# Down projection of the expert layer written token-major straight into PSUM without the final transposes, with cross-attention, residual and router steps re-timed around it

A Trainium2 kernel in raw Bass, reviewed for correctness before it was run.

## The reference

~~~python
import numpy as np
import jax
import jax.numpy as jnp
def _softmax(x, axis=-1):
    return jax.nn.softmax(x, axis=axis)
def _gelu(x):
    return jax.nn.gelu(x, approximate=True)
def _silu(x):
    return jax.nn.silu(x)
def _sigmoid(x):
    return jax.nn.sigmoid(x)
def _layernorm(x, axis=-1, eps=1e-05):
    m = jnp.mean(x, axis=axis, keepdims=True)
    v = jnp.var(x, axis=axis, keepdims=True)
    return (x - m) / jnp.sqrt(v + eps)
def _scatter_add(tgt, idx, src, axis=0):
    return tgt.at[idx].add(src)
def _segment_sum(src, seg, n):
    return jax.ops.segment_sum(src, seg, n)
kernel_name = 'mk_decoder_preln_d1_seqx_r8_e9571b'
def setup_inputs(seed: int=0):
    np.random.seed(seed)
    _w = jnp.asarray
    def _rec_inputs():
        import jax
        import jax.numpy as jnp
        _rk = jax.random.key(seed)
        x = -0.0003929 + 0.9999 * jax.random.normal(jax.random.fold_in(_rk, 1), (16, 64, 128), jnp.float32)
        _lenS = 64 - jax.random.randint(jax.random.fold_in(_rk, 7), (16,), 0, max(1, 64 // 4) + 1, jnp.int32)
        _lenS2 = 64 - jax.random.randint(jax.random.fold_in(_rk, 8), (16,), 0, max(1, 64 // 4) + 1, jnp.int32)
        _ctx_768P = jax.random.normal(jax.random.fold_in(_rk, 11), (16, 16, 96), jnp.float32)
        _ctx_768c = jax.random.dirichlet(jax.random.fold_in(_rk, 511), 0.3 * jnp.ones((16,), jnp.float32), (16, 64))
        _ctx_768t = jnp.einsum('bsk,bkd->bsd', _ctx_768c, _ctx_768P)
        _ctx_768t = _ctx_768t * jax.lax.rsqrt(jnp.mean(jnp.square(_ctx_768t)) + 1e-12) * 0.953939
        ctx_768 = 2.09791e-05 + 1.00001 * (_ctx_768t + 0.3 * jax.random.normal(jax.random.fold_in(_rk, 611), (16, 64, 96), jnp.float32))
        return (x, ctx_768)
    x, ctx_768 = _rec_inputs()
    def _L0_attn_setup():
        import jax, jax.numpy as jnp
        import numpy as np
        HIDDEN = 128
        HEADS = 16
        HEAD_DIM = HIDDEN // HEADS
        ROPE_BASE = 10000.0
        def _rope_cos_sin(seq_len, dim):
            inv_freq = 1.0 / ROPE_BASE ** (jnp.arange(0, dim, 2, dtype=jnp.float32) / dim)
            t = jnp.arange(seq_len, dtype=jnp.float32)
            freqs = jnp.einsum('i,j->ij', t, inv_freq)
            emb = jnp.concatenate([freqs, freqs], axis=-1)
            return (jnp.cos(emb), jnp.sin(emb))
        def _apply_rope(x, cos, sin):
            x1, x2 = (x[..., 0::2], x[..., 1::2])
            c = cos[..., :x1.shape[-1]]
            s = sin[..., :x1.shape[-1]]
            return jnp.concatenate([x1 * c - x2 * s, x1 * s + x2 * c], axis=-1)
        key = jax.random.key(seed)
        ks = jax.random.split(key, 9)
        B, S = (4, 256)
        lim = 1.0 / np.sqrt(HIDDEN)
        def lin(kw, kb):
            W = jax.random.uniform(kw, (HIDDEN, HIDDEN), jnp.float32, -lim, lim)
            b = jax.random.uniform(kb, (HIDDEN,), jnp.float32, -lim, lim)
            return (W, b)
        Wq, bq = lin(ks[0], ks[1])
        Wk, bk = lin(ks[2], ks[3])
        Wv, bv = lin(ks[4], ks[5])
        Wo, bo = lin(ks[6], ks[7])
        x = jax.random.normal(ks[8], (B, S, HIDDEN), jnp.float32)
        return {'x': x, 'Wq': Wq, 'bq': bq, 'Wk': Wk, 'bk': bk, 'Wv': Wv, 'bv': bv, 'Wo': Wo, 'bo': bo}
    _L0_attn_all = _L0_attn_setup()
    _L0_attn_in = {k: v for k, v in _L0_attn_all.items() if k in ('Wq', 'bq', 'Wk', 'bk', 'Wv', 'bv', 'Wo', 'bo')}
    del _L0_attn_all
    def _L0_xattn_setup():
        import jax, jax.numpy as jnp
        import numpy as np
        HEADS = 8
        DIM_HEAD = 64
        QUERY_DIM = 128
        CONTEXT_DIM = 96
        INNER = HEADS * DIM_HEAD
        key = jax.random.key(seed)
        ks = jax.random.split(key, 7)
        B, Sq, Skv = (4, 512, 128)
        x = jax.random.normal(ks[0], (B, Sq, QUERY_DIM), dtype=jnp.float32)
        context = jax.random.normal(ks[1], (B, Skv, CONTEXT_DIM), dtype=jnp.float32)
        Wq = jax.random.normal(ks[2], (QUERY_DIM, INNER), dtype=jnp.float32) * QUERY_DIM ** (-0.5)
        Wk = jax.random.normal(ks[3], (CONTEXT_DIM, INNER), dtype=jnp.float32) * CONTEXT_DIM ** (-0.5)
        Wv = jax.random.normal(ks[4], (CONTEXT_DIM, INNER), dtype=jnp.float32) * CONTEXT_DIM ** (-0.5)
        Wo = jax.random.normal(ks[5], (INNER, QUERY_DIM), dtype=jnp.float32) * INNER ** (-0.5)
        bo = jax.random.normal(ks[6], (QUERY_DIM,), dtype=jnp.float32) * 0.01
        return {'x': x, 'context': context, 'Wq': Wq, 'Wk': Wk, 'Wv': Wv, 'Wo': Wo, 'bo': bo}
    _L0_xattn_all = _L0_xattn_setup()
    _L0_xattn_in = {k: v for k, v in _L0_xattn_all.items() if k in ('Wq', 'Wk', 'Wv', 'Wo', 'bo')}
    del _L0_xattn_all
    def _L0_ffn_setup():
        import jax, jax.numpy as jnp
        import numpy as np
        B, L, D = (4, 256, 128)
        E, K, S = (8, 2, 2)
        F = 176
        SCALE = 1.0
        INIT = 0.02
        def _swiglu(x, wg, wu, wd):
            return jax.nn.silu(x @ wg) * (x @ wu) @ wd
        key = jax.random.key(seed)
        ks = jax.random.split(key, 8)
        return {'hidden_states': jax.random.normal(ks[0], (B, L, D), jnp.float32), 'gate_w': jax.random.normal(ks[1], (D, E), jnp.float32) * INIT, 'exp_gate': jax.random.normal(ks[2], (E, D, F), jnp.float32) * INIT, 'exp_up': jax.random.normal(ks[3], (E, D, F), jnp.float32) * INIT, 'exp_down': jax.random.normal(ks[4], (E, F, D), jnp.float32) * INIT, 'sh_gate': jax.random.normal(ks[5], (S, D, F), jnp.float32) * INIT, 'sh_up': jax.random.normal(ks[6], (S, D, F), jnp.float32) * INIT, 'sh_down': jax.random.normal(ks[7], (S, F, D), jnp.float32) * INIT}
    _L0_ffn_all = _L0_ffn_setup()
    _L0_ffn_in = {k: v for k, v in _L0_ffn_all.items() if k in ('gate_w', 'exp_gate', 'exp_up', 'exp_down', 'sh_gate', 'sh_up', 'sh_down')}
    del _L0_ffn_all
    return {'x': x, 'ctx_768': ctx_768, 'L0_attn_Wq': _L0_attn_in['Wq'], 'L0_attn_bq': _L0_attn_in['bq'], 'L0_attn_Wk': _L0_attn_in['Wk'], 'L0_attn_bk': _L0_attn_in['bk'], 'L0_attn_Wv': _L0_attn_in['Wv'], 'L0_attn_bv': _L0_attn_in['bv'], 'L0_attn_Wo': _L0_attn_in['Wo'], 'L0_attn_bo': _L0_attn_in['bo'], 'L0_xattn_Wq': _L0_xattn_in['Wq'], 'L0_xattn_Wk': _L0_xattn_in['Wk'], 'L0_xattn_Wv': _L0_xattn_in['Wv'], 'L0_xattn_Wo': _L0_xattn_in['Wo'], 'L0_xattn_bo': _L0_xattn_in['bo'], 'L0_ffn_gate_w': _L0_ffn_in['gate_w'], 'L0_ffn_exp_gate': _L0_ffn_in['exp_gate'], 'L0_ffn_exp_up': _L0_ffn_in['exp_up'], 'L0_ffn_exp_down': _L0_ffn_in['exp_down'], 'L0_ffn_sh_gate': _L0_ffn_in['sh_gate'], 'L0_ffn_sh_up': _L0_ffn_in['sh_up'], 'L0_ffn_sh_down': _L0_ffn_in['sh_down']}
def reference(x, ctx_768, L0_attn_Wq, L0_attn_bq, L0_attn_Wk, L0_attn_bk, L0_attn_Wv, L0_attn_bv, L0_attn_Wo, L0_attn_bo, L0_xattn_Wq, L0_xattn_Wk, L0_xattn_Wv, L0_xattn_Wo, L0_xattn_bo, L0_ffn_gate_w, L0_ffn_exp_gate, L0_ffn_exp_up, L0_ffn_exp_down, L0_ffn_sh_gate, L0_ffn_sh_up, L0_ffn_sh_down):
    import jax
    import jax.numpy as jnp
    def _L0_attn_ref(x, Wq, bq, Wk, bk, Wv, bv, Wo, bo):
        import jax, jax.numpy as jnp
        import numpy as np
        HIDDEN = 128
        HEADS = 16
        HEAD_DIM = HIDDEN // HEADS
        ROPE_BASE = 10000.0
        def _rope_cos_sin(seq_len, dim):
            inv_freq = 1.0 / ROPE_BASE ** (jnp.arange(0, dim, 2, dtype=jnp.float32) / dim)
            t = jnp.arange(seq_len, dtype=jnp.float32)
            freqs = jnp.einsum('i,j->ij', t, inv_freq)
            emb = jnp.concatenate([freqs, freqs], axis=-1)
            return (jnp.cos(emb), jnp.sin(emb))
        def _apply_rope(x, cos, sin):
            x1, x2 = (x[..., 0::2], x[..., 1::2])
            c = cos[..., :x1.shape[-1]]
            s = sin[..., :x1.shape[-1]]
            return jnp.concatenate([x1 * c - x2 * s, x1 * s + x2 * c], axis=-1)
        B, S, _ = x.shape
        scale = HEAD_DIM ** (-0.5)
        def proj(W, b):
            y = jnp.einsum('bsd,ed->bse', x, W) + b
            return y.reshape(B, S, HEADS, HEAD_DIM).transpose(0, 2, 1, 3)
        q = proj(Wq, bq)
        k = proj(Wk, bk)
        v = proj(Wv, bv)
        cos, sin = _rope_cos_sin(S, HEAD_DIM)
        cos = cos[None, None]
        sin = sin[None, None]
        q = _apply_rope(q, cos, sin) * scale
        k = _apply_rope(k, cos, sin)
        attn = jnp.einsum('bhsd,bhtd->bhst', q, k)
        attn = jax.nn.softmax(attn, axis=-1)
        out = jnp.einsum('bhst,bhtd->bhsd', attn, v)
        out = out.transpose(0, 2, 1, 3).reshape(B, S, HIDDEN)
        return jnp.einsum('bsd,ed->bse', out, Wo) + bo
    def _L0_xattn_ref(x, context, Wq, Wk, Wv, Wo, bo):
        import jax, jax.numpy as jnp
        import numpy as np
        HEADS = 8
        DIM_HEAD = 64
        QUERY_DIM = 128
        CONTEXT_DIM = 96
        INNER = HEADS * DIM_HEAD
        B, Sq, _ = x.shape
        h, d = (HEADS, DIM_HEAD)
        scale = d ** (-0.5)
        q = (x @ Wq).reshape(B, Sq, h, d).transpose(0, 2, 1, 3)
        k = (context @ Wk).reshape(B, -1, h, d).transpose(0, 2, 1, 3)
        v = (context @ Wv).reshape(B, -1, h, d).transpose(0, 2, 1, 3)
        scores = jnp.einsum('bhid,bhjd->bhij', q, k) * scale
        attn = jax.nn.softmax(scores, axis=-1)
        out = jnp.einsum('bhij,bhjd->bhid', attn, v)
        out = out.transpose(0, 2, 1, 3).reshape(B, Sq, h * d)
        return out @ Wo + bo
    def _L0_ffn_ref(hidden_states, gate_w, exp_gate, exp_up, exp_down, sh_gate, sh_up, sh_down):
        import jax, jax.numpy as jnp
        import numpy as np
        B, L, D = (4, 256, 128)
        E, K, S = (8, 2, 2)
        F = 176
        SCALE = 1.0
        INIT = 0.02
        def _swiglu(x, wg, wu, wd):
            return jax.nn.silu(x @ wg) * (x @ wu) @ wd
        Bx, Lx, Dx = hidden_states.shape
        x = hidden_states.reshape(-1, Dx)
        T = x.shape[0]
        shared = jnp.zeros_like(x)
        for i in range(sh_gate.shape[0]):
            shared = shared + _swiglu(x, sh_gate[i], sh_up[i], sh_down[i])
        logits = x @ gate_w
        probs = jax.nn.softmax(logits.astype(jnp.float32), axis=-1)
        w, sel = jax.lax.top_k(probs, K)
        w = w / jnp.sum(w, axis=-1, keepdims=True)
        w = w.astype(hidden_states.dtype)
        Wte = jnp.zeros((T, exp_gate.shape[0]), hidden_states.dtype)
        Wte = Wte.at[jnp.arange(T)[:, None], sel].add(w)
        routed = jnp.zeros_like(x)
        for e in range(exp_gate.shape[0]):
            routed = routed + Wte[:, e:e + 1] * _swiglu(x, exp_gate[e], exp_up[e], exp_down[e])
        out = shared + SCALE * routed
        return out.reshape(Bx, Lx, Dx)
    x = x + _L0_attn_ref(_layernorm(x, axis=-1), L0_attn_Wq, L0_attn_bq, L0_attn_Wk, L0_attn_bk, L0_attn_Wv, L0_attn_bv, L0_attn_Wo, L0_attn_bo)
    x = x + _L0_xattn_ref(_layernorm(x, axis=-1), ctx_768, L0_xattn_Wq, L0_xattn_Wk, L0_xattn_Wv, L0_xattn_Wo, L0_xattn_bo)
    x = x + _L0_ffn_ref(_layernorm(x, axis=-1), L0_ffn_gate_w, L0_ffn_exp_gate, L0_ffn_exp_up, L0_ffn_exp_down, L0_ffn_sh_gate, L0_ffn_sh_up, L0_ffn_sh_down)
    return x
_drawn_inputs = setup_inputs
def setup_inputs(seed=0):
    import zlib
    import numpy as np
    out = dict(_drawn_inputs(seed))
    spreads = {}
    factors = {'L0_attn_Wq': 4.032,
     'L0_attn_bq': 8.0,
     'L0_attn_Wk': 3.958,
     'L0_attn_bk': 8.0,
     'L0_xattn_bo': 6.099,
     'L0_ffn_gate_w': 8.0,
     'L0_ffn_exp_gate': 8.0,
     'L0_ffn_exp_up': 8.0,
     'L0_ffn_exp_down': 8.0,
     'L0_ffn_sh_gate': 6.754,
     'L0_ffn_sh_up': 6.695,
     'L0_ffn_sh_down': 6.7}
    for name, (base, spread) in spreads.items():
        noise = np.random.default_rng([zlib.crc32(name.encode()), seed]).standard_normal(out[name].shape)
        drawn = base * np.exp(spread * noise) if base else spread * noise
        out[name] = jnp.asarray(drawn.astype(out[name].dtype))
    for name, factor in factors.items():
        out[name] = (out[name] * factor).astype(out[name].dtype)
    return out
~~~

## The kernel before

This version passed the check below.

Parts that the change does not touch are left out, as marked.

~~~python
from contextlib import ExitStack
import numpy as np
import concourse.bass as bass
from concourse import mybir
P = 128
B, S, D = 16, 64, 128
T = B * S
NT = T // P
HALF = T // 2
TPH = NT // 2
BPH = B // 2
H1, D1 = 16, 8
G, HG = 4, 4
H2, D2 = 8, 64
HP = H2 // 2
DC = 96
E, F, NSH = 8, 176, 2
FT = (E + NSH) * F
KT = -(-FT // P)
RT = E * F // P
assert RT * P == E * F
EPS = 1e-5
SCALE1, SCALE2 = D1 ** -0.5, D2 ** -0.5
NU1, NU = 16, 24
BLK = 8
WLO = 32
ORDER = list(range(RT, KT)) + list(range(RT)) + list(range(RT)) + list(range(RT, KT))
MISC = (["ln1_0", "q_0", "k_0", "ln1_1", "q_1", "k_1", "v_0", "cv_0", "cv_1", "q_2", "k_2", "v_1",
         "q_3", "k_3", "cv_2", "cv_3", "wo_0", "ln2_0", "kx_4"]
        + [f"xq_0_{i}" for i in range(HP)] + ["kx_5", "kx_6", "wo_1", "kx_7", "cv_4", "ln2_1", "cv_5"]
        + [f"xq_1_{i}" for i in range(HP)] + ["cv_6", "xwo_0", "cv_7", "xwo_1", "xwo_2"]
        + [f"xwo_{p}" for p in range(3, 6)] + ["ln3_0", "xwo_6", "gate_0", "xwo_7"]
        + ["wt_0", "ln3_1", "gate_1", "wt_1", "y_0", "y_1"])
LN = ["ln1_0", "ln1_1", "ln2_0", "ln2_1", "ln3_0", "ln3_1"]
def decoder_layer(nc, x, ctxT, attn_w, attn_b, bias_rows, xw_q, xw_k, xw_v, xw_o, gate_w, w_gate, w_up,
                  w_down, consts, rope, selector, out):
    f32, f16, i32 = mybir.dt.float32, mybir.dt.float16, mybir.dt.int32
    ALU, ACT, AX = mybir.AluOpType, mybir.ActivationFunctionType, mybir.AxisListType
    ctx = ExitStack()
    with ctx:
        def sb(name, shape, dt=f32):
            return ctx.enter_context(nc.sbuf_tensor(name, shape, dt))
        def sem(name):
            return ctx.enter_context(nc.semaphore(name))
        x_sb = sb("x_sb", [P, NT, D])
        xb_sb = sb("xb_sb", [P, NT, D])
        x2_sb = sb("x2_sb", [P, NT, D])
        x2b_sb = x_sb
        x3_sb = xb_sb
# ... lines 50 to 57 left out
        CH = H2 * D2
# ... lines 59 to 76 left out
        QT = 4 * S
        t12 = sb("t12", [D, 2 * HALF])
        OT = t12
# ... lines 80 to 83 left out
        VM = sb("VM", [P, 2, NT, G, 2, 32])
# ... lines 85 to 88 left out
        NE = 4
# ... lines 90 to 94 left out
        NPT = 6
        PT = sb("PT", [P, NPT, BLK * S])
# ... lines 97 to 104 left out
        lm = sb("lm", [P, TPH])
        gt, eq = (qkr[:, i * TPH * E * E:(i + 1) * TPH * E * E].rearrange("p (n e f) -> p n e f", n=TPH, e=E)
                  for i in range(2))
        rank = sb("rank", [P, TPH, E])
        lsft = sb("lsft", [P, TPH, E])
        lex = sb("lex", [P, TPH, E])
        wk = sb("wk", [P, TPH, E])
        wsum = sb("wsum", [P, TPH])
        wrec = sb("wrec", [P, TPH])
        wte = sb("wte", [P, TPH, E])
        wT = sb("wT", [P, T], f16)
        ffn = qG[:, :, :].rearrange("p g t -> p (g t)").rearrange("p (n t) -> p n t", t=HALF)
        sg, hu, hh = ffn[:, 0:2, :], ffn[:, 2:4, :], ffn[:, 4:6, :]
        hs = ffn[:, 6:8, :].bitcast(f16).rearrange("p r (i t) -> p r i t", i=2)
        raw = qG[:, :, :].rearrange("p g t -> p (g t)")
        attn_raw, xwq_raw = raw[:, 0:5 * D], raw[:, 5 * D:5 * D + CH]
        yT = qkr[:, HALF:]
        y_sb = x2_sb
        bank = [ctx.enter_context(nc.psum_tensor(f"bank{i}", [P, 512], f32)) for i in range(8)]
        sbank = lambda u: bank[u % 3]
        tbank = lambda u: bank[3 + u % 2]
        kxbank = lambda i: bank[min(3 + i, 5)]
        pvb = bank[5]
        gbank = lambda u: bank[u % 2]
        ubank = lambda u: bank[2 + u % 2]
        wbank = bank[4]
        ld = {n: sem(f"ld_{n}") for n in ("x0", "x1", "ctx", "aw", "wo", "ab", "rows", "xq", "xk", "xv", "xo", "gw",
                                          "cst", "rope", "sel")}
        chunk_in = [sem(f"chunk_in{i}") for i in range(2)]
# ... lines 134 to 164 left out
        cv_ready = sem("cv_ready")
        qx_ready = sem("qx_ready")
        xb_ready = sem("xb_ready")
        lsft_ready, lex_ready = sem("lsft_ready"), sem("lex_ready")
        wte_ready = sem("wte_ready")
        g_full, u_full, w_full = sem("g_full"), sem("u_full"), sem("w_full")
        sg_ready = sem("sg_ready")
        hu_ready = sem("hu_ready")
        h_ready = sem("h_ready")
        h_hi = sem("h_hi")
        h_lo = sem("h_lo")
        down_done = sem("down_done")
        yT_ready = sem("yT_ready")
        y_ready = sem("y_ready")
        stored = sem("stored")
        def misc(name):
            i = MISC.index(name)
            return i % 2, i // 2
        def misc_claim(pe, name):
            b, n = misc(name)
            if n:
                pe.wait_ge(misc_free[b], n)
            return bank[6 + b], misc_full[b]
        def misc_read(eng, name):
            b, n = misc(name)
            eng.wait_ge(misc_full[b], n + 1)
            return bank[6 + b], misc_free[b]
        def routed_before(u):
# ... lines 193 to 195 left out
        CHUNKS = []
# ... lines 197 to 202 left out
        CHUNK_AT = [3, 4, 7, 8, 10, 11, 12, 13, 14, 15, 16, 20, 21]
# ... lines 204 to 210 left out
        def _(sp):
            def load(name, dst, src):
                sp.dma_start(dst, src).then_inc(ld[name], 16)
            def load_x(hf):
                sp.dma_start(x_sb[:, hf * TPH:(hf + 1) * TPH, :],
                             x[hf * HALF:(hf + 1) * HALF].rearrange("(n p) d -> p n d", p=P)).then_inc(ld[f"x{hf}"], 16)
            load_x(0)
            load("xk", xwk_sb[0:DC, :], xw_k)
# ... lines 219 to 235 left out
            for hf in range(2):
                sp.wait_ge(y_ready, hf + 1)
                sp.dma_start(out[hf * HALF:(hf + 1) * HALF].rearrange("(n p) d -> p n d", p=P),
                             y_sb[:, hf * TPH:(hf + 1) * TPH, :]).then_inc(stored, 16)
            sp.wait_ge(stored, 32)
        @block.gpsimd
        def _(pool):
# ... lines 243 to 269 left out
            def split_h(u):
                r = rows(ORDER[u])
                pool.wait_ge(h_hi, u + 1)
                nc.gpsimd.tensor_tensor(hs[0:r, u % 2, 1, :], hh[0:r, u % 2, :], hs[0:r, u % 2, 0, :],
                                        ALU.subtract).then_inc(h_lo, 1)
            def divide(u):
                pool.wait_ge(r_ready, u - NU1 + 1)
                v = ex[:, u % NE, :].rearrange("p (c t) -> p c t", t=S)
                nc.gpsimd.tensor_tensor(v, v, rs[:, u % NE, :].unsqueeze(2).broadcast_to([P, BLK, S]),
# ... lines 279 to 311 left out
            split_chunk(10)
            for u in range(NU1, NU):
                divide(u)
                if u == 17:
                    inverse_std(3)
                if u == 19:
                    x2_bias(1)
                if u == 23:
                    inverse_std(4)
                if u in (20, 21):
                    split_chunk(u - 9)
            for u in range(2 * KT - 2):
                split_h(u)
                if u == 0:
                    inverse_std(5)
        @block.scalar
        def _(act):
            def copy_kx(i):
                hp, hf = i % HP, i // HP
                if hf == 0:
                    act.wait_ge(kx_full, i + 1)
                    ps, free = kxbank(i), kx_free
                else:
                    ps, free = misc_read(act, f"kx_{i}")
                if i == 0:
                    act.wait_ge(ld["cst"], 16)
                src = ps[:, :].rearrange("p (b t) -> p b t", t=S)
                for j in range(2):
                    ins = nc.scalar.activation(kxM[:, hp, hf * BPH:(hf + 1) * BPH, j, :], src, ACT.Copy,
                                               scale=mask_h2[:, j:j + 1])
                ins.then_inc(free, 1)
            def split_weights(dst, src, name):
                act.wait_ge(ld[name], 16)
                nc.scalar.copy(dst, src).then_inc(aw_hi, 1)
            def chunk_float16(c):
                _, dst, r, cols = CHUNKS[c]
                landed(act, c)
                nc.scalar.copy(dst[0:r, 0, cols], stage[c % 2][0:r, 0:cols.stop - cols.start]).then_inc(chunk_hi, 1)
            def copy_xnT(stage, hf):
                ps, _ = misc_read(act, f"ln{stage}_{hf}")
                nc.scalar.copy(xnT[:, 0, hf * HALF:(hf + 1) * HALF], ps[:, :]).then_inc(xnT_hi, 1)
            def copy_v(hf):
                if hf == 0:
                    act.wait_ge(zeroed, 1)
                ps, free = misc_read(act, f"v_{hf}")
                for b2 in range(2):
                    for h2 in range(2):
# ... lines 359 to 361 left out
                        for a in range(2):
                            col = (2 * a + h2) * D1
                            ins = nc.scalar.copy(dst[:, :, a, col:col + D1], src[:, :, a, :])
                ins.then_inc(free, 1)
            def mask_q0():
                act.wait_ge(rot_ready, 1)
# ... lines 368 to 371 left out
            def exponentials(u):
# ... lines 373 to 375 left out
                nc.scalar.activation(ex[:, u % NE, :], sh[:, u % 2, :], ACT.Exp,
                                     scale=SCALE1 if u < NU1 else SCALE2).then_inc(e_ready, 1)
            def copy_t(u):
                act.wait_ge(t_full, u + 1)
                if u < NU1:
                    if u >= NPT:
                        act.wait_ge(pv_full, (u - NPT) // 4 + 1)
                    nc.scalar.copy(PT[:, u % NPT, :], tbank(u)[:, :]).then_inc(t_copied, 1)
                else:
                    if u == NU1:
                        act.wait_ge(zeroed, 3)
                    if u >= NU1 + 2:
                        act.wait_ge(pv_full, 4 + u - 2 - NU1 + 1)
                    src = tbank(u)[:, :].rearrange("p (c s) -> p c s", s=S)
                    for j in range(2):
# ... lines 391 to 393 left out
            def copy_cv(p):
                ps, free = misc_read(act, f"cv_{p}")
                for b2 in range(2):
                    for h2 in range(2):
                        src = ps[b2 * S:(b2 + 1) * S, :].rearrange("p (n h d) -> p n h d", h=2, d=D2)[:, :, h2, :]
                        ins = nc.scalar.copy(Vx[h2 * S:(h2 + 1) * S, 2 * p + b2, :, :], src)
                ins.then_inc(free, 1)
            def bias_ot(quad):
                act.wait_ge(pv_copied, quad + 1)
                o = OT[:, quad * QT:(quad + 1) * QT]
                nc.scalar.activation(o, o, ACT.Identity, bias=attn_b_sb[:, 4:5]).then_inc(ot_ready, 1)
            def copy_xq(hf):
                act.wait_ge(s_full, NU1 if hf else NU1 // 2)
                for hp in range(HP):
                    ps, free = misc_read(act, f"xq_{hf}_{hp}")
                    nc.scalar.copy(qx[:, hp, hf * HALF:(hf + 1) * HALF], ps[:, :]).then_inc(free, 1)
            def copy_otx(p):
                act.wait_ge(pv_full, 4 + p + 1)
                if p >= 2:
                    b, n = misc(f"xwo_{p - 2}")
                    act.wait_ge(misc_full[b], n + 1)
                nc.scalar.copy(OTx[:, p % 2, :, :].rearrange("p k s -> p (k s)"), pvb[:, :]).then_inc(pv_copied, 1)
            def router_exp(hf):
                act.wait_ge(lsft_ready, hf + 1)
# ... lines 418 to 420 left out
            def silu(u):
                r = rows(ORDER[u])
                act.wait_ge(g_full, u + 1)
                if u >= 2:
                    act.wait_ge(hu_ready, u - 1)
                nc.scalar.activation(sg[0:r, u % 2, :], gbank(u)[0:r, :], ACT.Silu).then_inc(sg_ready, 1)
            def h_float16(u):
                r = rows(ORDER[u])
                act.wait_ge(h_ready, u + 1)
                if u >= 2:
                    act.wait_ge(down_done, u - 1)
                nc.scalar.copy(hs[0:r, u % 2, 0, :], hh[0:r, u % 2, :]).then_inc(h_hi, 1)
            def copy_yT(hf):
                act.wait_ge(down_done, KT * (hf + 1))
                if hf:
                    b, n = misc("y_0")
                    act.wait_ge(misc_full[b], n + 1)
                nc.scalar.copy(yT, pvb[:, :]).then_inc(yT_ready, 1)
            act.dma_start(ctxT_sb[0:DC, :], ctxT).then_inc(ld["ctx"], 16)
            act.dma_start(consts_sb[:], consts).then_inc(ld["cst"], 16)
            act.dma_start(attn_b_sb[:], attn_b).then_inc(ld["ab"], 16)
            split_weights(attn_w_sb[:, 0].rearrange("p k d -> p (k d)"), attn_raw, "aw")
            copy_xnT(1, 0)
            split_weights(xwq_sb[:, 0], xwq_raw, "xq")
            copy_kx(0)
            copy_kx(1)
            copy_xnT(1, 1)
            mask_q0()
            copy_kx(2)
            for j in range(NU + 4):
                if j == 16:
                    copy_t(14)
                    copy_t(15)
                if j == 18:
                    copy_t(16)
                if j == 19:
                    copy_xnT(2, 1)
                if j < NU:
                    exponentials(j)
                if j == 17:
                    bias_ot(3)
                if j == 0:
                    copy_v(0)
                if j in (1, 2):
                    copy_cv(j - 1)
                if j in (9, 12):
                    bias_ot(j // 3 - 3)
                if j == 16:
                    bias_ot(2)
                if 2 <= j < NU + 2 and not 16 <= j <= 19:
                    copy_t(j - 2)
                if j == 3:
                    copy_kx(3)
# ... lines 474 to 479 left out
                if j == 15:
                    copy_kx(4)
                    copy_xq(0)
                if j == 16:
                    copy_kx(5)
                if j == 17:
                    copy_kx(6)
                if j == 18:
                    copy_kx(7)
                    copy_cv(4)
                if j == 19:
                    copy_t(17)
                if j == 25:
                    copy_xnT(3, 0)
                if j - 3 >= NU1 and j - 3 < NU:
                    copy_otx(j - 3 - NU1)
                if j == 19:
                    copy_cv(5)
                    copy_xq(1)
                    copy_cv(6)
                if j == 20:
                    copy_cv(7)
                if j == 27:
                    router_exp(0)
                if j in CHUNK_AT:
                    chunk_float16(CHUNK_AT.index(j))
            for u in range(2 * KT + 1):
                if u < 2 * KT:
                    silu(u)
                if u:
                    h_float16(u - 1)
                if u == 4:
                    copy_xnT(3, 1)
                if u == 7:
                    router_exp(1)
                if u == KT + 1:
                    copy_yT(0)
            copy_yT(1)
        @block.vector
        def _(dve):
            chain = [0]
            def link(ins):
                chain[0] += 1
                ins.then_inc(dve_c, 1)
                dve.wait_ge(dve_c, chain[0])
            def statistics(k, src):
                hf = k % 2
                for n in range(TPH):
                    ins = nc.vector.bn_stats(st[:, n, :], src[:, hf * TPH + n, :])
                link(ins)
# ... lines 530 to 533 left out
            def normalise(k, src):
                hf = k % 2
                dve.wait_ge(rstd_ready, k + 1)
                if k >= 2:
                    b, n = misc(LN[k - 2])
                    dve.wait_ge(misc_full[b], n + 1)
                for n in range(TPH):
                    ins = nc.vector.tensor_scalar(xn_sb[:, hf, n, :], src[:, hf * TPH + n, :], mv[:, hf, n, 0:1],
                                                  rstd[:, hf, n:n + 1], ALU.subtract, ALU.mult)
                ins.then_inc(xn_ready, 1)
            def rest_xnT(k):
                tok = slice(k % 2 * HALF, (k % 2 + 1) * HALF)
                ps, free = misc_read(dve, LN[k])
                dve.wait_ge(xnT_hi, k + 1)
                nc.vector.tensor_tensor(xnT[:, 1, tok], ps[:, :], xnT[:, 0, tok], ALU.subtract).then_inc(free, 1)
            def rotate(quad):
                if quad == 0:
# ... lines 551 to 554 left out
                for k, name in enumerate("qk"):
                    ps, free = misc_read(dve, f"{name}_{quad}")
                    for i in range(2):
                        ins = nc.vector.scalar_tensor_tensor(
# ... lines 559 to 561 left out
                            rope_sb[:, i:i + 1, :].broadcast_to([D, 4, S]), ALU.add, ALU.mult)
                    ins.then_inc(free, 1)
                for name in "qk":
                    b, n = misc(f"{name}_{quad}")
# ... lines 566 to 592 left out
            def sums(u):
                dve.wait_ge(e_ready, u + 1)
                if u >= NU1 + NE:
                    dve.wait_ge(p_ready, u - NU1 - NE + 1)
                link(nc.vector.reduce_sum(ls[:, u % NE, :], ex[:, u % NE, :].rearrange("p (c t) -> p c t", t=S), AX.X))
                nc.vector.reciprocal(rs[:, u % NE, :], ls[:, u % NE, :]).then_inc(r_ready, 1)
            def divide_ot(quad):
                dve.wait_ge(pv_full, quad + 1)
                link(nc.vector.reciprocal(rsum[:], pvb[:, QT:2 * QT]))
# ... lines 602 to 606 left out
            def add_x2(hf):
# ... lines 608 to 610 left out
                nc.vector.tensor_tensor(x2_sb[:, tl, :].rearrange("p n d -> p (n d)"), ps[:, :],
                                        xb_sb[:, tl, :].rearrange("p n d -> p (n d)"), ALU.add).then_inc(free, 1)
                b, n = misc(f"wo_{hf}")
                dve.wait_ge(misc_free[b], n + 1)
            def add_x3(p):
                if p in (0, TPH):
                    dve.wait_ge(xb_ready, 2 + p // TPH)
                ps, free = misc_read(dve, f"xwo_{p}")
                nc.vector.tensor_tensor(x3_sb[:, p, :], ps[:, 0:D], x2b_sb[:, p, :], ALU.add).then_inc(free, 1)
                if p % TPH == TPH - 1:
                    b, n = misc(f"xwo_{p}")
# ... lines 622 to 624 left out
            def route_shift(hf):
                ps, free = misc_read(dve, f"gate_{hf}")
                link(nc.vector.tensor_copy(lg[:].rearrange("p n e -> p (n e)"), ps[:, 0:TPH * E]))
                nc.vector.reduce_max(lm[:], ps[:, 0:TPH * E].rearrange("p (n e) -> p n e", e=E), AX.X).then_inc(free, 1)
                b, n = misc(f"gate_{hf}")
                dve.wait_ge(misc_free[b], n + 1)
# ... lines 631 to 644 left out
            def route_weights(hf):
# ... lines 646 to 649 left out
                if hf:
                    b, n = misc("wt_0")
                    dve.wait_ge(misc_full[b], n + 1)
                nc.vector.tensor_tensor(wte[:], wk[:], wrec[:].unsqueeze(2).broadcast_to([P, TPH, E]),
                                        ALU.mult).then_inc(wte_ready, 1)
                dve.wait_ge(wte_ready, hf + 1)
            def split_wT(hf):
# ... lines 657 to 660 left out
                link(nc.vector.tensor_copy(wT[0:E, tok], ps[0:E, :]))
                nc.vector.tensor_tensor(wT[WLO:WLO + E, tok], ps[0:E, :], wT[0:E, tok], ALU.subtract).then_inc(free, 1)
                b, n = misc(f"wt_{hf}")
                dve.wait_ge(misc_free[b], n + 1)
# ... lines 665 to 675 left out
                if routed:
                    dve.wait_ge(w_full, routed_before(u) + 1)
                    nc.vector.tensor_tensor(hh[:, u % 2, :], wbank[:, :], hu[:, u % 2, :], ALU.mult).then_inc(h_ready, 1)
                else:
                    dve.sem_inc(h_ready, 1)
            def rest_h(u):
                r = rows(ORDER[u])
                dve.wait_ge(h_hi, u + 1)
                dve.wait_ge(h_lo, u)
                nc.vector.tensor_tensor(hs[0:r, u % 2, 1, :], hh[0:r, u % 2, :], hs[0:r, u % 2, 0, :],
                                        ALU.subtract).then_inc(h_lo, 1)
            def add_y(hf):
                ps, free = misc_read(dve, f"y_{hf}")
                tl = slice(hf * TPH, (hf + 1) * TPH)
                nc.vector.tensor_tensor(y_sb[:, tl, :].rearrange("p n d -> p (n d)"), ps[:, :],
                                        x3_sb[:, tl, :].rearrange("p n d -> p (n d)"), ALU.add).then_inc(y_ready, 1)
            for t in (ctxT_sb, xwk_sb, xwv_sb):
                nc.vector.memset(t[DC:P, :], 0.0).then_inc(padded, 1)
            dve.wait_ge(ld["x0"], 16)
            statistics(0, x_sb)
            normalise(0, x_sb)
            dve.wait_ge(ld["x1"], 16)
            statistics(1, x_sb)
            rest_xnT(0)
            normalise(1, x_sb)
            rotate(0)
            mask_k(0)
            rest_xnT(1)
            for j in range(NU + 4):
                if j < NU:
                    shift(j)
                if j == 17:
                    divide_ot(3)
                if NU1 < j < NU and j not in (18, 20):
                    sums(j - 1)
                if j == NU - 1:
                    sums(j)
                if j == 17:
                    sums(17)
                    add_x2(1)
                    statistics(3, x2_sb)
                if j == 1:
                    rotate(1)
                if j == 2:
                    mask_k(1)
# ... lines 721 to 729 left out
                                            ALU.subtract).then_inc(gw_split, 1)
                if j == 9:
                    divide_ot(0)
                if j == 12:
                    divide_ot(1)
                if j == 14:
                    add_x2(0)
                    statistics(2, x2_sb)
                if j == 15:
                    normalise(2, x2_sb)
                    rest_xnT(2)
                    divide_ot(2)
                if j == 18:
                    normalise(3, x2_sb)
                if j == 19:
                    rest_xnT(3)
                    sums(19)
                if 0 <= j - 4 - NU1 < NT:
                    add_x3(j - 4 - NU1)
                if j == 23:
                    statistics(4, x3_sb)
                if j == 24:
                    normalise(4, x3_sb)
                if j == 25:
                    rest_xnT(4)
                if j == 26:
                    route_shift(0)
                    route_compare()
                    route_rank()
                    route_weights(0)
            for u in range(2 * KT):
                hidden(u)
                if u == 0:
                    statistics(5, x3_sb)
                if u == 1:
                    split_wT(0)
                if u == 2:
                    normalise(5, x3_sb)
                if u == 4:
                    rest_xnT(5)
                if u == 6:
                    route_shift(1)
                if u == 7:
                    route_compare()
                if u == 8:
                    route_rank()
                if u == 9:
                    route_weights(1)
                if u == 11:
                    split_wT(1)
                if u == KT + 3:
                    add_y(0)
                if u == 2 * KT - 1:
                    rest_h(u - 1)
            rest_h(2 * KT - 1)
            add_y(1)
        @block.tensor
        def _(pe):
            mm = nc.tensor.matmul
            claimed = [0]
            def claim(name):
                assert MISC[claimed[0]] == name, (MISC[claimed[0]], name)
                claimed[0] += 1
                return misc_claim(pe, name)
            def mm3(ps, w, x, start=True, stop=True):
                mm(ps, w[0], x[0], start=start, stop=False)
                mm(ps, w[0], x[1], start=False, stop=False)
                return mm(ps, w[1], x[0], start=False, stop=stop)
            def tokens(a, b):
                return xnT[:, 0, a:b], xnT[:, 1, a:b]
            def context_keys(i):
# ... lines 801 to 811 left out
                mm(ps[:, :], xwk_sb[:, hp * P:(hp + 1) * P], ctxT_sb[:, hf * HALF:(hf + 1) * HALF],
                   start=True, stop=True).then_inc(full, 1)
            def transpose_xn(stage, hf):
                ps, full = claim(f"ln{stage}_{hf}")
# ... lines 816 to 818 left out
                for n in range(TPH):
                    ins = nc.tensor.transpose(ps[:, n * P:(n + 1) * P], xn_sb[:, hf, n, :], ident)
                ins.then_inc(full, 1)
            def xnT_wait(stage, hf):
                b, n = misc(f"ln{stage}_{hf}")
                pe.wait_ge(misc_free[b], n + 1)
            def queries_keys(quad):
# ... lines 826 to 828 left out
                for k, name in enumerate("qk"):
                    ps, full = claim(f"{name}_{quad}")
                    for i in range(2):
                        ins = mm3(ps[:, i * QT:(i + 1) * QT], [attn_w_sb[:, s, 2 * k + i, :] for s in range(2)],
                                  tokens(quad * QT, (quad + 1) * QT))
                    ins.then_inc(full, 1)
            def values(hf):
                xnT_wait(1, hf)
                ps, full = claim(f"v_{hf}")
                for n in range(TPH):
                    t = (hf * TPH + n) * P
                    ins = mm3(ps[:, n * P:(n + 1) * P], tokens(t, t + P), [attn_w_sb[:, s, 4, :] for s in range(2)])
                ins.then_inc(full, 1)
            def context_values(p):
                ps, full = claim(f"cv_{p}")
                if p == 0:
                    pe.wait_ge(ld["xv"], 16)
                mm(ps[:, :], ctxT_sb[:, p * P:(p + 1) * P], xwv_sb[:, :], start=True, stop=True).then_inc(full, 1)
            def scores(u):
                if u >= 3:
                    pe.wait_ge(s_sub, u - 2)
# ... lines 850 to 880 left out
            def transpose_p(u):
                if u < NU1:
                    pe.wait_ge(e_ready, u + 1)
                else:
                    pe.wait_ge(p_ready, u - NU1 + 1)
                if u < 2:
                    pe.wait_ge(kx_free, u + 1)
# ... lines 888 to 891 left out
                ins.then_inc(t_full, 1)
            def attend(quad):
                pe.wait_ge(t_copied, 4 * quad + 4)
                if quad % 2 == 0:
# ... lines 896 to 914 left out
            def project_o(hf):
# ... lines 916 to 919 left out
                for n in range(TPH):
                    t = (hf * TPH + n) * P
                    ins = mm(ps[:, n * P:(n + 1) * P], OT[:, t:t + P], wo_sb[:, :], start=True, stop=True)
                ins.then_inc(full, 1)
            def cross_queries(hf):
                if hf == 0:
                    pe.wait_ge(aw_lo, 2)
                xnT_wait(2, hf)
                for hp in range(HP):
                    ps, full = claim(f"xq_{hf}_{hp}")
                    mm3(ps[:, :], [xwq_sb[:, s, hp * P:(hp + 1) * P] for s in range(2)],
                        tokens(hf * HALF, (hf + 1) * HALF)).then_inc(full, 1)
            def cross_attend(p):
                u = NU1 + p
# ... lines 934 to 945 left out
            def cross_project(p):
# ... lines 947 to 950 left out
                for k in range(HP):
                    ins = mm(ps[:, 0:D], OTx[:, p % 2, k, :], xwo_sb[:, k, :], start=(k == 0), stop=(k == HP - 1))
                ins.then_inc(full, 1)
            def gate(hf):
                ps, full = claim(f"gate_{hf}")
# ... lines 956 to 958 left out
                for n in range(TPH):
                    t = (hf * TPH + n) * P
                    ins = mm3(ps[:, n * E:(n + 1) * E], tokens(t, t + P), [gate_sb[:, s, :] for s in range(2)])
                ins.then_inc(full, 1)
            def transpose_w(hf):
                ps, full = claim(f"wt_{hf}")
                pe.wait_ge(wte_ready, hf + 1)
                for n in range(TPH):
                    ins = nc.tensor.transpose(ps[0:E, n * P:(n + 1) * P], wte[:, n, :], ident)
                ins.then_inc(full, 1)
            def expert_up(u):
                hf, k = u // KT, ORDER[u]
                r = rows(k)
                x = tokens(hf * HALF, (hf + 1) * HALF)
                if u == 0:
                    pe.wait_ge(chunk_lo, len(CHUNKS))
                    pe.wait_ge(s_sub, NU)
                    pe.wait_ge(t_copied, NU)
                if u == KT:
                    xnT_wait(3, 1)
                if u >= 2:
                    pe.wait_ge(sg_ready, u - 1)
                mm3(gbank(u)[0:r, :], [wg_sb[:, s, k * P:k * P + r] for s in range(2)], x).then_inc(g_full, 1)
                if u >= 2:
                    pe.wait_ge(hu_ready, u - 1)
                mm3(ubank(u)[0:r, :], [wu_sb[:, s, k * P:k * P + r] for s in range(2)], x).then_inc(u_full, 1)
            def spread_w(u):
                hf, k = u // KT, ORDER[u]
                if k >= RT:
                    return
                if routed_before(u) == hf * RT:
                    b, n = misc(f"wt_{hf}")
                    pe.wait_ge(misc_free[b], n + 1)
                    if hf == 0:
                        pe.wait_ge(ld["sel"], 16)
                pe.wait_ge(h_ready, u)
                mm(wbank[:, :], sel_sb[:, k * P:(k + 1) * P], wT[:, hf * HALF:(hf + 1) * HALF],
                   start=True, stop=True).then_inc(w_full, 1)
            def expert_down(u):
                hf, k = u // KT, ORDER[u]
                r = rows(k)
                if u == 0:
                    pe.wait_ge(pv_copied, 4 + NT)
                if u == KT:
                    pe.wait_ge(yT_ready, 1)
                pe.wait_ge(h_lo, u + 1)
                mm3(pvb[:, :], [wd_sb[0:r, s, k * D:(k + 1) * D] for s in range(2)],
                    [hs[0:r, u % 2, s, :] for s in range(2)], start=(u % KT == 0),
                    stop=(u % KT == KT - 1)).then_inc(down_done, 1)
            def transpose_y(hf):
                ps, full = claim(f"y_{hf}")
                pe.wait_ge(yT_ready, hf + 1)
                for n in range(TPH):
                    ins = nc.tensor.transpose(ps[:, n * P:(n + 1) * P], yT[:, n * P:(n + 1) * P], ident)
                ins.then_inc(full, 1)
            context_keys(0)
            transpose_xn(1, 0)
            context_keys(1)
            queries_keys(0)
            transpose_xn(1, 1)
            context_keys(2)
            scores(0)
            scores(1)
            queries_keys(1)
            scores(2)
            context_keys(3)
            values(0)
            context_values(0)
            context_values(1)
            scores(3)
            for i in range(NU):
                transpose_p(i)
# ... lines 1031 to 1040 left out
                if i in (5, 8, 12):
                    attend((5, 8, 12).index(i))
                if i == 10:
                    project_o(0)
                if i == 12:
                    transpose_xn(2, 0)
                if i == 13:
                    context_keys(4)
                if i == 14:
                    cross_queries(0)
                if i == 15:
                    context_keys(5)
                    scores(16)
                    scores(17)
                    attend(3)
                    scores(18)
                    context_keys(6)
                    project_o(1)
                    scores(19)
                    context_keys(7)
                if i == 17:
                    context_values(4)
                    transpose_xn(2, 1)
                if i - 1 >= NU1:
                    cross_attend(i - 1 - NU1)
                if i == 17:
                    context_values(5)
                    cross_queries(1)
                if i == 18:
                    context_values(6)
                    scores(20)
                    scores(21)
                if i in (18, 19):
                    scores(i + 4)
# ... lines 1075 to 1081 left out
            gate(0)
            cross_project(NT - 1)
            for u in range(2 * KT):
                expert_up(u)
                if u == 1:
                    transpose_w(0)
                if u == 4:
                    transpose_xn(3, 1)
                if u == 6:
                    gate(1)
                if u == 11:
                    transpose_w(1)
                spread_w(u)
                if u >= 2:
                    expert_down(u - 2)
                if u == KT + 4:
                    transpose_y(0)
            expert_down(2 * KT - 2)
            expert_down(2 * KT - 1)
            transpose_y(1)
def _tables():
    f = np.float32
    row = np.arange(P)
    ident = np.eye(P, dtype=f)
    mask_h4 = (row[:, None] // D1 % HG == np.arange(HG)).astype(f)
    mask_h2 = (row[:, None] // S == np.arange(2)).astype(f)
    mask_g = (row[:, None] // (HG * D1) == np.arange(G)).astype(f)
    tri = np.broadcast_to((np.arange(E)[None, :] < np.arange(E)[:, None]).astype(f).reshape(1, E * E), (P, E * E))
    ones_h = np.concatenate([(np.arange(HG * D1)[None, :] // D1 == 2 * a + row[:, None] // S).astype(f)
                             for a in range(2)], axis=1)
    consts = np.concatenate([ident, mask_h4, mask_h2, mask_g, tri, ones_h], axis=1)
    inv_freq = (f(1.0) / f(10000.0) ** (np.arange(0, D1, 2, dtype=f) / f(D1))).astype(f)
    freqs = (np.arange(S, dtype=f)[None, :] * inv_freq[row % D1 % 4][:, None]).astype(f)
# ... lines 1115 to 1121 left out
def kernel(**inputs):
# ... lines 1123 to 1147 left out
    args = [nc.dram_tensor(k, v.shape, mybir.dt.from_np(v.dtype), kind="ExternalInput").ap()
            for k, v in arrays.items()]
    out = nc.dram_tensor("out_dram", (T, D), mybir.dt.float32, kind="ExternalOutput").ap()
# ... lines 1151 to 1154 left out
~~~

## The change

The expert down projection now uses the float16 hidden activations as the stationary operand and the down weights as the moving one. Its result therefore lands as [tokens, D] in `pvb` and needs neither the copy to `yT` nor the transposes. The matmuls on the high halves start as soon as `h_hi` allows, and the low-half matmuls follow after `h_lo`, so the low split overlaps with PE work. The vector engine adds the residual directly from PSUM. `attend(3)`, `divide_ot(3)`, `bias_ot(3)`, `add_x3` and the last layer norm's statistics are moved to shorten stalls.

~~~diff
--- before.py
+++ after.py
@@ -29,9 +29,9 @@
          "q_3", "k_3", "cv_2", "cv_3", "wo_0", "ln2_0", "kx_4"]
         + [f"xq_0_{i}" for i in range(HP)] + ["kx_5", "kx_6", "wo_1", "kx_7", "cv_4", "ln2_1", "cv_5"]
         + [f"xq_1_{i}" for i in range(HP)] + ["cv_6", "xwo_0", "cv_7", "xwo_1", "xwo_2"]
         + [f"xwo_{p}" for p in range(3, 6)] + ["ln3_0", "xwo_6", "gate_0", "xwo_7"]
-        + ["wt_0", "ln3_1", "gate_1", "wt_1", "y_0", "y_1"])
+        + ["wt_0", "ln3_1", "gate_1", "wt_1"])
 LN = ["ln1_0", "ln1_1", "ln2_0", "ln2_1", "ln3_0", "ln3_1"]
 def decoder_layer(nc, x, ctxT, attn_w, attn_b, bias_rows, xw_q, xw_k, xw_v, xw_o, gate_w, w_gate, w_up,
                   w_down, consts, rope, selector, out):
     f32, f16, i32 = mybir.dt.float32, mybir.dt.float16, mybir.dt.int32
@@ -117,9 +117,8 @@
         sg, hu, hh = ffn[:, 0:2, :], ffn[:, 2:4, :], ffn[:, 4:6, :]
         hs = ffn[:, 6:8, :].bitcast(f16).rearrange("p r (i t) -> p r i t", i=2)
         raw = qG[:, :, :].rearrange("p g t -> p (g t)")
         attn_raw, xwq_raw = raw[:, 0:5 * D], raw[:, 5 * D:5 * D + CH]
-        yT = qkr[:, HALF:]
         y_sb = x2_sb
         bank = [ctx.enter_context(nc.psum_tensor(f"bank{i}", [P, 512], f32)) for i in range(8)]
         sbank = lambda u: bank[u % 3]
         tbank = lambda u: bank[3 + u % 2]
@@ -173,9 +172,8 @@
         h_ready = sem("h_ready")
         h_hi = sem("h_hi")
         h_lo = sem("h_lo")
         down_done = sem("down_done")
-        yT_ready = sem("yT_ready")
         y_ready = sem("y_ready")
         stored = sem("stored")
         def misc(name):
             i = MISC.index(name)
@@ -321,9 +319,9 @@
                 if u in (20, 21):
                     split_chunk(u - 9)
             for u in range(2 * KT - 2):
                 split_h(u)
-                if u == 0:
+                if u == 1:
                     inverse_std(5)
         @block.scalar
         def _(act):
             def copy_kx(i):
@@ -429,14 +427,8 @@
                 act.wait_ge(h_ready, u + 1)
                 if u >= 2:
                     act.wait_ge(down_done, u - 1)
                 nc.scalar.copy(hs[0:r, u % 2, 0, :], hh[0:r, u % 2, :]).then_inc(h_hi, 1)
-            def copy_yT(hf):
-                act.wait_ge(down_done, KT * (hf + 1))
-                if hf:
-                    b, n = misc("y_0")
-                    act.wait_ge(misc_full[b], n + 1)
-                nc.scalar.copy(yT, pvb[:, :]).then_inc(yT_ready, 1)
             act.dma_start(ctxT_sb[0:DC, :], ctxT).then_inc(ld["ctx"], 16)
             act.dma_start(consts_sb[:], consts).then_inc(ld["cst"], 16)
             act.dma_start(attn_b_sb[:], attn_b).then_inc(ld["ab"], 16)
             split_weights(attn_w_sb[:, 0].rearrange("p k d -> p (k d)"), attn_raw, "aw")
@@ -454,12 +446,12 @@
                 if j == 18:
                     copy_t(16)
                 if j == 19:
                     copy_xnT(2, 1)
+                if j == 17:
+                    bias_ot(3)
                 if j < NU:
                     exponentials(j)
-                if j == 17:
-                    bias_ot(3)
                 if j == 0:
                     copy_v(0)
                 if j in (1, 2):
                     copy_cv(j - 1)
@@ -488,12 +480,12 @@
                     copy_kx(7)
                     copy_cv(4)
                 if j == 19:
                     copy_t(17)
+                if j - 3 >= NU1 and j - 3 < NU:
+                    copy_otx(j - 3 - NU1)
                 if j == 25:
                     copy_xnT(3, 0)
-                if j - 3 >= NU1 and j - 3 < NU:
-                    copy_otx(j - 3 - NU1)
                 if j == 19:
                     copy_cv(5)
                     copy_xq(1)
                     copy_cv(6)
@@ -511,11 +503,8 @@
                 if u == 4:
                     copy_xnT(3, 1)
                 if u == 7:
                     router_exp(1)
-                if u == KT + 1:
-                    copy_yT(0)
-            copy_yT(1)
         @block.vector
         def _(dve):
             chain = [0]
             def link(ins):
@@ -684,11 +673,11 @@
                 dve.wait_ge(h_lo, u)
                 nc.vector.tensor_tensor(hs[0:r, u % 2, 1, :], hh[0:r, u % 2, :], hs[0:r, u % 2, 0, :],
                                         ALU.subtract).then_inc(h_lo, 1)
             def add_y(hf):
-                ps, free = misc_read(dve, f"y_{hf}")
+                dve.wait_ge(down_done, KT * (hf + 1))
                 tl = slice(hf * TPH, (hf + 1) * TPH)
-                nc.vector.tensor_tensor(y_sb[:, tl, :].rearrange("p n d -> p (n d)"), ps[:, :],
+                nc.vector.tensor_tensor(y_sb[:, tl, :].rearrange("p n d -> p (n d)"), pvb[:, :],
                                         x3_sb[:, tl, :].rearrange("p n d -> p (n d)"), ALU.add).then_inc(y_ready, 1)
             for t in (ctxT_sb, xwk_sb, xwv_sb):
                 nc.vector.memset(t[DC:P, :], 0.0).then_inc(padded, 1)
             dve.wait_ge(ld["x0"], 16)
@@ -703,10 +692,10 @@
             rest_xnT(1)
             for j in range(NU + 4):
                 if j < NU:
                     shift(j)
-                if j == 17:
-                    divide_ot(3)
+                if 0 <= j - 5 - NU1 < NT:
+                    add_x3(j - 5 - NU1)
                 if NU1 < j < NU and j not in (18, 20):
                     sums(j - 1)
                 if j == NU - 1:
                     sums(j)
@@ -738,32 +727,33 @@
                 if j == 15:
                     normalise(2, x2_sb)
                     rest_xnT(2)
                     divide_ot(2)
+                if j == 16:
+                    divide_ot(3)
                 if j == 18:
                     normalise(3, x2_sb)
                 if j == 19:
                     rest_xnT(3)
                     sums(19)
-                if 0 <= j - 4 - NU1 < NT:
-                    add_x3(j - 4 - NU1)
-                if j == 23:
+                if j == 24:
                     statistics(4, x3_sb)
-                if j == 24:
+                if j == 25:
                     normalise(4, x3_sb)
-                if j == 25:
+                if j == 26:
                     rest_xnT(4)
-                if j == 26:
+                if j == 27:
                     route_shift(0)
                     route_compare()
                     route_rank()
                     route_weights(0)
             for u in range(2 * KT):
                 hidden(u)
                 if u == 0:
-                    statistics(5, x3_sb)
+                    add_x3(NT - 1)
                 if u == 1:
                     split_wT(0)
+                    statistics(5, x3_sb)
                 if u == 2:
                     normalise(5, x3_sb)
                 if u == 4:
                     rest_xnT(5)
@@ -776,9 +766,9 @@
                 if u == 9:
                     route_weights(1)
                 if u == 11:
                     split_wT(1)
-                if u == KT + 3:
+                if u == KT + 1:
                     add_y(0)
                 if u == 2 * KT - 1:
                     rest_h(u - 1)
             rest_h(2 * KT - 1)
@@ -999,19 +989,21 @@
                 r = rows(k)
                 if u == 0:
                     pe.wait_ge(pv_copied, 4 + NT)
                 if u == KT:
-                    pe.wait_ge(yT_ready, 1)
+                    pe.wait_ge(y_ready, 1)
+                w = [wd_sb[0:r, s, k * D:(k + 1) * D] for s in range(2)]
+                first, last = u % KT == 0, u % KT == KT - 1
+                pe.wait_ge(h_hi, u + 1)
+                for n in range(TPH):
+                    for s in range(2):
+                        mm(pvb[:, n * P:(n + 1) * P], hs[0:r, u % 2, 0, n * P:(n + 1) * P], w[s],
+                           start=(first and s == 0), stop=False, skip_group_check=True)
                 pe.wait_ge(h_lo, u + 1)
-                mm3(pvb[:, :], [wd_sb[0:r, s, k * D:(k + 1) * D] for s in range(2)],
-                    [hs[0:r, u % 2, s, :] for s in range(2)], start=(u % KT == 0),
-                    stop=(u % KT == KT - 1)).then_inc(down_done, 1)
-            def transpose_y(hf):
-                ps, full = claim(f"y_{hf}")
-                pe.wait_ge(yT_ready, hf + 1)
                 for n in range(TPH):
-                    ins = nc.tensor.transpose(ps[:, n * P:(n + 1) * P], yT[:, n * P:(n + 1) * P], ident)
-                ins.then_inc(full, 1)
+                    ins = mm(pvb[:, n * P:(n + 1) * P], hs[0:r, u % 2, 1, n * P:(n + 1) * P], w[0],
+                             start=False, stop=last, skip_group_check=True)
+                ins.then_inc(down_done, 1)
             context_keys(0)
             transpose_xn(1, 0)
             context_keys(1)
             queries_keys(0)
@@ -1050,13 +1042,13 @@
                     cross_queries(0)
                 if i == 15:
                     context_keys(5)
                     scores(16)
+                    attend(3)
                     scores(17)
-                    attend(3)
-                    scores(18)
                     context_keys(6)
                     project_o(1)
+                    scores(18)
                     scores(19)
                     context_keys(7)
                 if i == 17:
                     context_values(4)
@@ -1093,13 +1085,10 @@
                     transpose_w(1)
                 spread_w(u)
                 if u >= 2:
                     expert_down(u - 2)
-                if u == KT + 4:
-                    transpose_y(0)
             expert_down(2 * KT - 2)
             expert_down(2 * KT - 1)
-            transpose_y(1)
 def _tables():
     f = np.float32
     row = np.arange(P)
     ident = np.eye(P, dtype=f)
~~~

## The check

The check is the build for the chip, then a run in the instruction-level simulator with its race detector on. The run must end, and the outputs must be finite and agree with the reference within bounds. The ways it can end:

A. it passes
B. a data race: two accesses to the same memory (SBUF, PSUM or DRAM) that nothing orders, a PSUM bank conflict among them
C. a semaphore race: a wait that different increments can meet, or an increment or clear that is not ordered with a wait and can change what the wait sees
D. deadlock or hang: instructions wait on each other for ever, whether the build finds the cycle, the simulator stops, or the run times out
E. NaN or inf turns up in an output or on the way
F. wrong values: finite, but they differ from the reference by more than the check allows
G. a read of memory that was never written or still holds another tile's data, or an access out of bounds
H. the build refuses the kernel: no space, an operand or instruction that the hardware rules do not allow, or a check of the builder such as low-precision accumulation
I. the chip stops the program with an error

## The review, before the run

**PSUM accumulation in `expert_down` (most risk).** Four [128, 128] outputs share bank 5 through `pvb[:, n * P:(n + 1) * P]`. The stationary operand has 128 columns, so each output covers all four quadrants. The flag is `start=(first and s == 0)` inside `for n`, so at u = 0 and u = KT every n issues its own start. The Trainium skill's page "PSUM — Partial Sum Buffer" says that a starting matmul clears the written bits of the whole 2 KiB bank on the quadrants it writes, and leaves the data alone. Trace for u = 0:
- n=0: start, columns 0–127 overwritten and their bits set; s=1 adds.
- n=1: start clears the bits of all 512 columns; only 128–255 are set again.
- n=2 and n=3: the same. After the loop only columns 384–511 have bits set.
- Low loop, `start=False`: n=0..2 find clear bits and overwrite. The products `hs_hi*w[0] + hs_hi*w[1]` of the first tile are lost. n=3 adds correctly.

Later tiles (u = 1..13) add properly because every bit is set by then. The result lacks nearly all of the first tile for three of four token tiles in each half, that is 6 of 8. In both halves the groups of the earlier slices are still open when the next start comes. Elsewhere the visible column groups (`queries_keys`, `values`, `gate`) finish one slice before the next start, which is safe. Here the low pass returns to slices whose bits are gone. `skip_group_check=True` turns off the check that would plausibly object.

**Size of the loss.** `ORDER[0]` is 11, so u = 0 is the first 128 of 352 shared rows. Gate and up weights have std about 0.134 over 128 normalised inputs, so each projection has std about 1.5 and h is of order 1. The down sum over 128 rows with std 0.134 is then of order 1 to 2 per element. In the second half, u = KT loses tile 0, a routed expert, wherever its weight is nonzero. This is far beyond rounding, and finite.

**Order on `pvb`.** The first write waits `pv_copied, 4 + NT`. `add_y(0)` waits `down_done, KT`, and the write at u = KT waits `y_ready, 1`. DVE reaches `add_y(0)` at u = 15 after `hidden(15)`. PE issues `expert_down(13)` at u = 15 and needs `y_ready` only at u = 16. There is no cycle and no bank conflict.

**`hs` reuse.** `h_float16(u)` waits `down_done, u - 1`, which is incremented by the last low matmul. `split_h` follows through `h_hi`. Safe.

**Layout.** `hs[0:r, u % 2, 0, ...]` is [r, 128] and `w[s]` is [r, 128], so the output is tokens by D. That matches the `p n d` view in `add_y`. Safe.

**Misc banks.** `y_0` and `y_1` were last in MISC, so no other parity moves. `kx_6`, `wo_1`, `kx_7` are still claimed in that order.

**Attention re-timing.** `attend(3)` needs `t_copied` 16, from `copy_t(15)` at ACT j = 16, before `exponentials(16)`. `divide_ot(3)` at DVE j = 16 feeds `bias_ot(3)` at ACT j = 17, then `project_o(1)`. `scores(17)` precedes that, so `shift(17)` is not held. No cycle.

**`add_x3` later.** j = 21..27 gives p = 0..6, and p = 7 follows `hidden(0)`. `add_x3(3)` precedes `statistics(4)`, and `add_x3(7)` precedes `statistics(5)`. `xwo_7` needs only `add_x3(6)`; `expert_up(0)` does not wait for `add_x3(7)`. Safe.

**`inverse_std(5)` after `split_h(1)`.** `h_hi` 2 comes from `h_float16(1)`, after `silu(2)`, which needs `expert_up(2)` and `hidden(0)`. None of these waits on `normalise(5)`. Safe.

**Uninitialised data.** Every column of `pvb` is written before `add_y`. The lost sums are replaced by finite low products, so no NaN.

The place that deserves the least trust is the per-slice start flag in `expert_down`.

A 6%, B 3%, C 1%, D 3%, E 1%, F 83%, G 1%, H 2%, I 0%.

Forecast: F.

## The result

The version gave wrong values.

~~~text
output 0 (16, 64, 128): relative error 2.865e-01 (under 2e-2 is asked for); farthest at (11, 34, 3): 4.548725605010986 for 21.356990814208984
~~~

## The repair

A later version passed the same check. Against the failing version:

~~~diff
--- before.py
+++ after.py
@@ -991,19 +991,19 @@
                     pe.wait_ge(pv_copied, 4 + NT)
                 if u == KT:
                     pe.wait_ge(y_ready, 1)
                 w = [wd_sb[0:r, s, k * D:(k + 1) * D] for s in range(2)]
                 first, last = u % KT == 0, u % KT == KT - 1
                 pe.wait_ge(h_hi, u + 1)
                 for n in range(TPH):
                     for s in range(2):
                         mm(pvb[:, n * P:(n + 1) * P], hs[0:r, u % 2, 0, n * P:(n + 1) * P], w[s],
-                           start=(first and s == 0), stop=False, skip_group_check=True)
+                           start=(first and n == 0 and s == 0), stop=False, skip_group_check=True)
                 pe.wait_ge(h_lo, u + 1)
                 for n in range(TPH):
                     ins = mm(pvb[:, n * P:(n + 1) * P], hs[0:r, u % 2, 1, n * P:(n + 1) * P], w[0],
                              start=False, stop=last, skip_group_check=True)
                 ins.then_inc(down_done, 1)
             context_keys(0)
             transpose_xn(1, 0)
             context_keys(1)
             queries_keys(0)
~~~

## Why

The fault is the start flag in the rewritten `expert_down`:

`start=(first and s == 0), stop=False, skip_group_check=True)`

It stands inside `for n in range(TPH)`, so in the first tile of each half it is true four times. All four starts fall on one bank, because the outputs are the slices `pvb[:, n * P:(n + 1) * P]` of bank 5. Each slice has 128 token rows, so each start covers all four quadrants. A start clears the written bits of the whole bank, not only those of its own 128 columns.

Order of events at u = 0, and again at u = KT = 14:
- n = 0 starts. Columns 0–127 hold the product of the high half with `w[0]`, and the product with `w[1]` is added.
- n = 1 starts and clears every bit in the bank. The data of columns 0–127 stays, but its bits are now clear. n = 2 and n = 3 do the same to the slices before them.
- After the loop only columns 384–511 have their bits set.
- The low pass runs with `start=False`. On slices 0, 1 and 2 it finds clear bits, so it overwrites the high products with the small product of the low half and `w[0]`. Slice 3 is added correctly.

From then on every bit is set and the other 13 tiles accumulate as intended. Three of the four token tiles in each half therefore lack almost the whole first tile. What replaces it is finite, so the outcome is wrong values and not NaN.

The message fits. The farthest element, (11, 34, 3), is token 11 · 64 + 34 = 738. It lies in the second half at offset 226, which is n = 226 // 128 = 1, one of the three damaged slices. `ORDER[14]` is 0, so its missing part is tile 0: 128 of the 176 hidden rows of expert 0. These rows count only for a token routed to expert 0, which the message does not show directly. The gap is 21.357 − 4.549 = 16.808.

The repair changes one line: `start=(first and n == 0 and s == 0)`. In each half only the first matmul into the bank now clears bits. The first matmuls of n = 1, 2 and 3 find clear bits, overwrite the old contents and set their bits. The low pass then adds everywhere. This cures the fault: the result is computed correctly, and `skip_group_check=True` is the same before and after.

Since that line alone turned the failure into a pass, the other parts of the change are not to blame. These include the dropped `yT` copy and transposes, `add_y` reading `pvb`, and the moved `attend(3)`, `divide_ot(3)`, `bias_ot(3)`, `add_x3`, `copy_otx`, `statistics` and `inverse_std(5)`.

Two things stay open. No run shows what the group check would have said without `skip_group_check=True`. The share of the 0.2865 relative error that comes from each half is not broken down either.

## On a chip

Yes, the chip would lose the same sums: the Trainium skill's page "PSUM — Partial Sum Buffer" reports, as measured on trn2, that a second start in the same bank and quadrants makes the first group's next matmul overwrite its partial sum. It raises no error, so only a comparison with a reference would show it. The faulty version was not run on a chip.

## The review in hindsight

The review was right in both letter and cause. The deciding step was to write out the four starts at u = 0 against one bank and then ask what the low pass would find: "After the loop only columns 384–511 have bits set." It also compared the new loop with `queries_keys`, `values` and `gate`, which finish one slice before the next start. That showed why a per-slice start works there and fails here.

Its count of 6 damaged token tiles out of 8 agrees with the location in the message, which falls in slice 1 of the second half. Its judgement that the re-timed waits were safe is borne out, because the repaired version keeps them all and passes. No real flaw stands out.

## What to carry to other kernels

When several column slices of one PSUM bank accumulate at the same time, let only the first matmul issued into that bank carry the start flag, check that its output covers every 32-partition quadrant that the other slices write, and let the other slices overwrite through their cleared bits. Where the slices share quadrants, a start flag per slice loses sums if an earlier slice still has matmuls to come when the next one starts. When a loop is split into two passes over the slices, write down the bits after the first pass, and do this with special care where a group check is switched off.
